# A change to a kernel

A Trainium2 kernel in raw Bass. Each change is traced through the code before it is run; then its result is given, and at the end why.

## The inputs

From the reference program:

~~~python
kernel_name = 'mk_adaln_ffn_d2_seqx_r4_3f4676'
~~~

The reference program's inputs, by name, type and shape:

~~~text
x: float32 [2, 1024, 256]
fside_16xSxS_0: float32 [16, 1024, 1024]
cond_64: float32 [2, 64]
mask_BxS_bk0: bool [2, 1024]
L0_cond_g_in: float32 [256]
L0_cond_null_attn_bias: float32 [16]
L0_cond_Wq: float32 [256, 1024]
L0_cond_Wkv: float32 [256, 128]
L0_cond_Wo: float32 [1024, 256]
L0_cond_g_out: float32 [256]
L0_ffn_weight: float32 [256, 256]
L1_cond_wt: float32 [8, 256]
L1_cond_wg: float32 [8, 64]
L1_cond_w_gate: float32 [8, 256, 128]
L1_cond_w_up: float32 [8, 256, 128]
L1_cond_w_down: float32 [8, 128, 256]
L1_cond_sw_gate: float32 [256, 256]
L1_cond_sw_up: float32 [256, 256]
L1_cond_sw_down: float32 [256, 256]
L1_ffn_ln1_weight: float32 [256]
L1_ffn_ln1_bias: float32 [256]
L1_ffn_ln2_weight: float32 [256]
L1_ffn_ln2_bias: float32 [256]
L1_ffn_qkv_weight: float32 [384, 256]
L1_ffn_proj_weight: float32 [256, 256]
L1_ffn_router_weight: float32 [8, 256]
L1_ffn_moe_w1: float32 [8, 256, 512]
L1_ffn_moe_w2: float32 [8, 512, 256]
~~~

## The kernel

This version passes the check below. Parts that the changes do not touch are left out, as marked.

~~~python
import concourse.bass as bass
from concourse import mybir
from contextlib import ExitStack
F32 = mybir.dt.float32
F32R = mybir.dt.float32r
BF16 = mybir.dt.bfloat16
U8 = mybir.dt.uint8
I32 = mybir.dt.int32
ALU = mybir.AluOpType
ACT = mybir.ActivationFunctionType
AX = mybir.AxisListType
P = 128
B, S, D = 2, 1024, 256
# ... lines 14 to 19 left out
CW = 512
# ... lines 21 to 27 left out
KV, HD = 4, 16
# ... lines 29 to 46 left out
COUPLES = GROUP // B
# ... lines 48 to 93 left out
        self.before = sbuf(st, "rt_before", [P, P], BF16)
# ... lines 95 to 109 left out
        self.earlier = sbuf(st, "rt_earlier", [1, E, E])
# ... lines 111 to 139 left out
def first_rows(nc, rt, count):
    return nc.values_load_multi_w_load_instructions(rt.row_of[0:1, 0:count], engines=[mybir.EngineType.SP], min_val=0,
# ... lines 142 to 215 left out
class GroupedTable:
# ... lines 217 to 220 left out
        self.before = sbuf(st, "gt_before", [P, GROUPS])
# ... lines 222 to 257 left out
    def turn(self, pe, ident, rows_ps, experts_ps):
        pe.transpose(rows_ps, self.entry[:, 0:1], ident)
        return pe.transpose(experts_ps, self.entry[:, 1:2], ident)
# ... lines 261 to 284 left out
def feed_forward_stage(nc, block, sbuf, psum, sem, aps, keep, inputs, weights, routing, routed_rows, scattered):
    xs, yacc, ident, ident_bf, xT_hi, xT_lo, power4, words_ready, w1_lo_ready, summed = keep
# ... lines 287 to 291 left out
    with ExitStack() as st:
# ... lines 293 to 301 left out
        earlier = room[:, GROUP * D:GROUP * D + GROUPS * E * E].rearrange("p (g e f) -> p g e f", e=E, f=E)
# ... lines 303 to 310 left out
        x1T = [sbuf(st, f"ff_x1T{i}", [P, DC, CW]) for i in range(2)]
# ... lines 312 to 317 left out
        slope = [sbuf(st, f"sh_slope{i}", [P, CW]) for i in range(2)]
        h = [sbuf(st, f"sh_h{i}", [P, CW]) for i in range(2)]
        h_hi = [sbuf(st, f"sh_h_hi{i}", [P, CW], F32R) for i in range(HBUFS)]
        h_lo = [sbuf(st, f"sh_h_lo{i}", [P, CW], F32R) for i in range(HBUFS)]
        zt_ps = psum(st, "zt_ps", [P, 2, DC, P])
        f_ps = psum(st, "f_ps", [P, 2, D])
        x_ps = psum(st, "x_ps", [P, CW])
        logits_ps = psum(st, "logits_ps", [P, CW])
        counts_ps = psum(st, "counts_ps", [P, CW])
        g_ps = [psum(st, "sh_g_ps", [P, CW])[:], zt_ps[:].rearrange("p t c n -> p (t c n)")]
        u_ps = [psum(st, "sh_u_ps", [P, CW])[:], f_ps[:].rearrange("p t d -> p (t d)")]
# ... lines 329 to 332 left out
        rows_ps, experts_ps = (counts_ps[0:1, CW // 2 + P * i:CW // 2 + P * (i + 1)] for i in range(2))
# ... lines 334 to 425 left out
        def _(dve):
# ... lines 427 to 466 left out
            def low(g, c):
                dve.wait_ge(hi_ready, DC * g + c + 1)
                cols = slice(CW * g, CW * g + CW)
# ... lines 470 to 607 left out
        def _(act):
# ... lines 609 to 627 left out
            def high(g, c):
                act.wait_ge(x1T_ready, DC * g + c + 1)
                act.activation(xT_hi[:, c, CW * g:CW * g + CW], x1T[g % 2][:, c, :], ACT.Copy).then_inc(hi_ready, 1)
# ... lines 631 to 732 left out
        def _(pe):
            def turn_z(g, half):
# ... lines 735 to 737 left out
                for t in range(2):
                    for c in range(DC):
                        last = pe.transpose(zt_ps[:, t, c, :], v[g % VBUFS][:, 2 * half + t, P * c:P * c + P], ident)
# ... lines 741 to 750 left out
            def turn_x(g, c):
                pe.wait_ge(x1_ready, 2 * g + 2)
                wait(pe, x1T_ready, DC * g + c)
                for t in range(GROUP):
                    last = pe.transpose(x_ps[:, P * t:P * t + P], xs[:, GROUP * g + t, P * c:P * c + P], ident)
# ... lines 756 to 764 left out
            def count(b):
# ... lines 766 to 770 left out
            def up(s):
                x, i = divmod(s, HALVES)
                cols = slice(CW * x, CW * x + CW)
# ... lines 774 to 802 left out
            idle_products(pe, ident, x_ps[:], 12)
# ... lines 804 to 822 left out
            count(0)
# ... lines 824 to 829 left out
            count(1)
# ... lines 831 to 836 left out
            count(2)
# ... lines 838 to 840 left out
            count(3)
# ... lines 842 to 848 left out
            table.turn(pe, ident, rows_ps, experts_ps).then_inc(entries_turned, 1)
            up(7)
            down(2, 0)
            down(2, 1)
            down(3, 0)
            down(3, 1)
class FirstPair:
    def __init__(self, sbuf, st, rt, sems, summed):
        self.buffers = [rt.all_rows[:, NT - GROUP * (k + 1):NT - GROUP * k, 0:D] for k in range(TOP)]
        self.stats = sbuf(st, "pa_stats_first", [P, GROUP, 6])
        self.mv = sbuf(st, "pa_mv_first", [P, GROUP, 2])
        self.rstd = sbuf(st, "pa_rstd_first", [P, GROUP])
        self.shift = sbuf(st, "pa_shift_first", [P, GROUP])
        self.parts_in, self.added, self.step, self.var_ready, self.rstd_ready, self.shift_ready = sems
        self.summed = summed
    def gather(self, pool, rt, parts, g, k, up_ready, down_ready, begun):
        wait(pool, self.added[k], g)
        for j in range(GROUP):
            n = begun + (GROUP * (TOP * g + k) + j) // 2
            if j % 2 == 0:
                pool.wait_ge(up_ready, min(n + 2, (ROUTED + 1) // 2))
            else:
                pool.wait_ge(down_ready, min(n, (ROUTED + 1) // 2))
            pool.indirect_dma_start(self.buffers[k][:, j, :], None, parts[0:P * tiles_until(g), :],
                                    bass.IndirectOffsetOnAxis(ap=rt.parts_at[:, GROUP * g + j, k:k + 1], axis=0)).then_inc(self.parts_in[k], 16)
    def add(self, dve, yacc, g, k):
        if (g, k) == (0, 0):
            dve.wait_ge(self.summed, NT // 2)
        dve.wait_ge(self.parts_in[k], 16 * GROUP * (g + 1))
        if k:
            dve.wait_ge(self.added[0], g + 1)
        mine = yacc[:, GROUP * g:GROUP * (g + 1), :]
        dve.tensor_tensor(mine, mine, self.buffers[k], ALU.add).then_inc(self.added[k], 1)
    def moments(self, dve, yacc):
        dve.wait_ge(self.added[1], 1)
        for j in range(GROUP):
            last = dve.bn_stats(self.stats[:, j, :], yacc[:, j, :])
        last.then_inc(self.step, 1)
        dve.wait_ge(self.step, 1)
        for j in range(GROUP):
            last = dve.bn_aggr(self.mv[:, j, :], self.stats[:, j, :])
        last.then_inc(self.step, 1)
        dve.wait_ge(self.step, 2)
        dve.tensor_scalar(self.rstd[:], self.mv[:, :, 1], EPS, None, ALU.add).then_inc(self.var_ready, 1)
    def power(self, pool, power4):
        pool.wait_ge(self.var_ready, 1)
        pool.tensor_tensor(self.rstd[:], self.rstd[:], power4, ALU.pow).then_inc(self.rstd_ready, 1)
    def shifts(self, dve):
        dve.wait_ge(self.rstd_ready, 1)
        dve.scalar_tensor_tensor(self.shift[:], self.mv[:, :, 0], -1.0, self.rstd[:], ALU.mult, ALU.mult).then_inc(self.shift_ready, 1)
    def normalise(self, act, yacc, j):
        return act.activation(self.buffers[0][:, j, :], yacc[:, j, :], ACT.Identity, scale=self.rstd[:, j:j + 1], bias=self.shift[:, j:j + 1])
def pair_attention_stage(nc, block, sbuf, psum, sem, aps, keep, routing, routed_rows, parts, out):
    xs, yacc, ident, power4, w2, w2_hi, w_in, w_used, scattered, smalls, loaded, first, first_in, w_proj, done_sems, first_pair, words_ready, w_lo_ready, out_stored = keep
    ln1_w, ln1_b, ln2_w, ln2_b, w_qkv, w_router = smalls
    rt = routing
    SMALL = KV * HD
    SPLIT = [0, 1, 2, 3, 5, 7, 6, 4]
    with ExitStack() as st:
        late = {e: [w2_hi[:, e, GROUP * D * r:GROUP * D * (r + 1)].bitcast(F32) for r in range(2)] for e in (4, 5, 6, 7)}
        late_parts = {(g, k): late[e][r].rearrange("p (t d) -> p t d", d=D)
                      for (g, k), (e, r) in {(2, 0): (7, 0), (2, 1): (7, 1), (3, 0): (6, 0), (3, 1): (5, 0)}.items()}
        first_added, second_added = first_pair.added
        prod = late[6][1][:, 0:COUPLES * D].rearrange("p (i h d) -> p i h d", i=COUPLES, h=H)
        less = [late[6][1][:, COUPLES * (D + 2 * SMALL * r):COUPLES * (D + 2 * SMALL * (r + 1))].rearrange("p (i n) -> p i n", i=COUPLES)
                for r in range(2)]
        xh = [rt.all_rows[:, GROUP * g:GROUP * (g + 1), 0:D] for g in (GROUPS - 1, GROUPS - 2)]
        kv_first = [sbuf(st, f"pa_kv{r}", [P, COUPLES, 2 * SMALL])[:] for r in range(2)]
        qkv_second = [sbuf(st, f"pa_qkv{r}", [P, COUPLES, QKV]) for r in range(2)]
        stats, mv, rstd, shift = ([[kept[:] if norm == 0 and g == 0 and kept is not None else sbuf(st, f"pa_{n}{norm}_{g}", [P, GROUP] + size)[:]
                                    for g in range(GROUPS)] for norm in range(2)]
                                  for n, size, kept in (("stats", [6], first_pair.stats), ("mv", [2], first_pair.mv), ("rstd", [], first_pair.rstd),
                                                        ("shift", [], first_pair.shift)))
        lT = [late[4][0].rearrange("p (c n) -> p c n", c=DC), sbuf(st, "pa_lT", [P, DC, CW])[:]]
        l2T = late[4][1].rearrange("p (c n) -> p c n", c=DC)
        score = [sbuf(st, f"pa_score{r}", [P, COUPLES, B, H]) for r in range(2)]
        sums = [sbuf(st, f"pa_sums{r}", [P, COUPLES, H]) for r in range(2)]
        table_room = lT[1][0:1].rearrange("o c n -> o (c n)")
        rt.begun, rt.over, rt.tile_row = (table_room[:, ROUTED * E * i:ROUTED * E * (i + 1)].rearrange("o (n e) -> o n e", e=E)
                                          for i in range(3))
        gate = sbuf(st, "pa_gate", [P, GROUP, E])
# ... lines 930 to 936 stand in the diff
        logits = logits_ps[:, 0:GROUP * E].rearrange("p (j e) -> p j e", e=E)
        counts = logits_ps[:, GROUP * E:2 * GROUP * E].rearrange("p (j e) -> p j e", e=E)
        totals = logits_ps[:, 2 * GROUP * E:(2 * GROUP + 1) * E]
        names = ("step first_turned attn_turned second_turned lT_ready attnT_ready l2T_ready "
                 "kv_ready q_ready kv_read q_read first_ready scores_ready exp_ready attn_ready proj_ready ha_ready summed logits_ready "
                 "logits_read gate_exp_ready chosen_ready counted placed table_step table_ready slabs_ready stored padded w_hi_ready").split()
        (step, first_turned, attn_turned, second_turned, lT_ready, attnT_ready, l2T_ready,
         kv_ready, q_ready, kv_read, q_read, first_ready, scores_ready, exp_ready, attn_ready, proj_ready, ha_ready, summed, logits_ready,
         logits_read, gate_exp_ready, chosen_ready, counted, placed, table_step, table_ready, slabs_ready, stored, padded, w_hi_ready) = (
             sem("pa_" + n) for n in names)
        normed = [sem(f"pa_normed{norm}") for norm in range(2)]
        shift_ready = [first_pair.shift_ready, sem("pa_shift_ready1")]
        late_in = {at: sem("pa_late_in{}_{}".format(*at)) for at in late_parts}
        var_ready, rstd_ready = [first_pair.var_ready, sem("pa_var_ready1")], [first_pair.rstd_ready, sem("pa_rstd_ready1")]
        LOADS = 16 * 7
        def tiles_of(tiles, g):
            return tiles[:, GROUP * g:GROUP * (g + 1), :]
        def source(norm, g, j):
            return yacc[:, GROUP * g + j, :]
        def heads(ap):
            return ap.rearrange("p (k d) -> p k d", d=HD).unsqueeze(2).broadcast_to([P, KV, H // KV, HD])
        def by_kv(ap):
            return ap.rearrange("p (k r d) -> p k r d", k=KV, d=HD)
        def per_head(ap):
            return ap.rearrange("p (k r) -> p k r", k=KV).unsqueeze(3).broadcast_to([P, KV, H // KV, HD])
        def values(g, b, i):
            return qkv_second[g % 2][:, i, D + SMALL:QKV] if b else kv_first[g % 2][:, i, SMALL:2 * SMALL]
        @block.sync
        def _(sp):
            def load_expert(e):
                sp.dma_start(w2[:, e, :].bitcast(F32), aps["m2_w"][e]).then_inc(w_in[e // 2], 16)
            load_expert(2)
            load_expert(3)
            sp.wait_ge(second_added, GROUPS)
            for e in range(4, E):
                load_expert(e)
            sp.dma_start(out[T:OUT_ROWS, :].rearrange("(n p) d -> p n d", p=P),
                         rt.padding[:, 0:D].unsqueeze(1).broadcast_to([P, 1 + SPARES, D])).then_inc(stored, 16)
            tiles = out[0:T, :].rearrange("(n p) d -> p n d", p=P)
            for g in range(GROUPS):
                sp.wait_ge(summed, g + 1)
                for b in range(B):
                    at = slot(b, COUPLES * g)
                    sp.dma_start(tiles[:, QT * b + COUPLES * g:QT * b + COUPLES * (g + 1), :], xs[:, at:at + COUPLES, :]).then_inc(stored, 16)
            sp.wait_ge(slabs_ready, 1)
            store_padding(sp, nc, rt, routed_rows, padded)
            sp.wait_ge(table_ready, 1)
            at = first_rows(nc, rt, len(first))
            sp.wait_ge(stored, 16 * (1 + GROUPS * B))
            sp.wait_ge(padded, 16 * E)
            sp.wait_ge(scattered, 16 * NT * TOP)
            for k in range(len(first)):
                sp.dma_start(first[k], routed_rows[bass.ds(at[k], P), :]).then_inc(first_in[k], 16)
        @block.gpsimd
        def _(pool):
            def power(norm, g):
                pool.wait_ge(var_ready[norm], g + 1)
                pool.tensor_tensor(rstd[norm][g], rstd[norm][g], power4, ALU.pow).then_inc(rstd_ready[norm], 1)
            def gather(g, k, j, behind=None):
                if behind:
                    pool.wait_ge(*behind)
                pool.indirect_dma_start(late_parts[g, k][:, j, :], None, parts[0:P * tiles_until(g), :],
                                        bass.IndirectOffsetOnAxis(ap=rt.parts_at[:, GROUP * g + j, k:k + 1], axis=0)).then_inc(late_in[g, k], 16)
            def scatter(g):
                pool.wait_ge(placed, g + 1)
                scatter_rows(pool, rt, range(GROUP * g, GROUP * (g + 1)), routed_rows, scattered)
            runs = [k for k, number in enumerate(done_sems) if k == 0 or number != done_sems[k - 1] + 1] + [len(done_sems)]
            gather(2, 0, 0)
            gather(2, 0, 1)
            gather(2, 0, 2)
            gather(2, 0, 3)
            power(0, 1)
            gather(2, 1, 0, (first_turned, 2))
            gather(2, 1, 1, (kv_ready, 1))
            gather(2, 1, 2, (q_ready, 1))
            gather(2, 1, 3, (first_turned, 4))
            for k, stores in enumerate(out_stored):
                pool.wait_ge(stores, 16 * (((ROUTED + 1) // 2 + len(out_stored) - 1 - k) // len(out_stored)))
            for begin, end in zip(runs, runs[1:]):
                pool.sem_clear(range(done_sems[begin], done_sems[end - 1] + 1))
# ... lines 1017 to 1037 left out
        def _(dve):
# ... lines 1039 to 1059 left out
            def differences(g):
                dve.wait_ge(q_read, g + 1)
                dve.wait_ge(kv_read, g + 1)
                dve.tensor_tensor(less[g % 2][:], kv_first[g % 2], qkv_second[g % 2][:, :, D:QKV], ALU.subtract).then_inc(step, steps.up())
            def products(g):
                dve.wait_ge(step, steps.here(0))
                for i in range(COUPLES):
                    last = dve.tensor_tensor(by_kv(prod[:, i].rearrange("p h d -> p (h d)")), by_kv(qkv_second[g % 2][:, i, 0:D]),
                                             heads(less[g % 2][:, i, 0:SMALL]), ALU.mult)
# ... lines 1069 to 1083 left out
            def weigh(g):
                dve.wait_ge(step, steps.here(0))
                for i in range(COUPLES):
                    last = dve.tensor_tensor(by_kv(prod[:, i].rearrange("p h d -> p (h d)")), heads(less[g % 2][:, i, SMALL:2 * SMALL]),
# ... lines 1088 to 1217 left out
        def _(act):
# ... lines 1219 to 1245 left out
            def keys_values(g):
                act.wait_ge(kv_ready, g + 1)
                wait(act, attn_ready, g - 1)
                act.activation(kv_first[g % 2], kv_ps, ACT.Copy).then_inc(kv_read, 1)
# ... lines 1250 to 1253 left out
            def first_rows_out(g):
                act.wait_ge(first_turned, DC * (g + 1))
                act.wait_ge(kv_read, g + 1)
# ... lines 1257 to 1312 left out
            first_rows_out(2)
            weights_high(2)
            queries(3)
            turned_attn(2, 0)
            turned_attn(2, 1)
            second_norm(1, 0)
            second_norm(1, 1)
            exponentials(3)
            first_rows_out(3)
            weights_high(3)
            turned_attn(3, 0)
            turned_attn(3, 1)
            gate_exponentials(1)
            weights_high(4)
            normalise(1, 2)
            second_norm(2, 0)
            second_norm(2, 1)
            weights_high(5)
            gate_exponentials(2)
            normalise(1, 3)
            second_norm(3, 0)
            second_norm(3, 1)
            weights_high(6)
            gate_exponentials(3)
            weights_high(7)
        @block.tensor
        def _(pe):
            def turn_first(g, c, read=None):
                pe.wait_ge(normed[0], g + 1)
                if read:
                    pe.wait_ge(*read)
                for j in range(GROUP):
                    last = pe.transpose(x_ps[c][:, P * j:P * j + P], xh[g % 2][:, j, P * c:P * c + P], ident)
                last.then_inc(first_turned, 1)
            def turn_attn(g, c, read):
                pe.wait_ge(attn_ready, g + 1)
                pe.wait_ge(first_ready, g + 1)
                pe.wait_ge(*read)
                for j in range(GROUP):
                    last = pe.transpose(x_ps[c][:, P * j:P * j + P], xh[g % 2][:, j, P * c:P * c + P], ident)
                last.then_inc(attn_turned, 1)
            def turn_second(g, c, read):
                pe.wait_ge(normed[1], g + 1)
                pe.wait_ge(*read)
                for j in range(GROUP):
                    last = pe.transpose(x_ps[c][:, P * j:P * j + P], rt.all_rows[:, GROUP * g + j, P * c:P * c + P], ident)
                last.then_inc(second_turned, 1)
            def keys_values(g):
                pe.wait_ge(lT_ready, DC * (g + 1))
                wait(pe, kv_read, g)
                for i in range(COUPLES):
                    for c in range(DC):
                        last = pe.matmul(kv_ps[:, i, :], lT[g % 2][:, c, P * i:P * i + P], w_qkv[:, c, D:QKV],
                                         start=(c == 0 and i == 0), stop=(c == DC - 1), skip_group_check=True)
                last.then_inc(kv_ready, 1)
            def queries(g):
                wait(pe, q_read, g)
                for i in range(COUPLES):
                    at = P * (COUPLES + i)
                    for c in range(DC):
                        last = pe.matmul(q_ps[:, i, 0:QKV], lT[g % 2][:, c, at:at + P], w_qkv[:, c, :], start=(c == 0), stop=(c == DC - 1))
                last.then_inc(q_ready, 1)
            def project(g):
                pe.wait_ge(attnT_ready, DC * (g + 1))
                wait(pe, ha_ready, g)
                for j in range(GROUP):
                    for c in range(DC):
                        last = pe.matmul(p_ps[:, j, :], lT[g % 2][:, c, P * j:P * j + P], w_proj[:, c, :], start=(c == 0 and j % 2 == 0),
                                         stop=(c == DC - 1), skip_group_check=True)
                last.then_inc(proj_ready, 1)
            def route(g, read=None):
                pe.wait_ge(l2T_ready, DC * (g + 1))
                if read:
                    pe.wait_ge(*read)
                for j in range(GROUP):
                    for c in range(DC):
                        last = pe.matmul(logits[:, j, :], l2T[:, c, P * j:P * j + P], w_router[:, c, :], start=(c == 0 and j == 0),
                                         stop=(c == DC - 1), skip_group_check=True)
                last.then_inc(logits_ready, 1)
            def count(g, read):
                pe.wait_ge(chosen_ready, g + 1)
                pe.wait_ge(*read)
# ... lines 1395 to 1414 stand in the diff
            queries(2)
# ... lines 1416 to 1421 stand in the diff
            turn_attn(2, 1, (lT_ready, 8))
            count(0, (logits_read, 1))
            turn_second(1, 0, (attnT_ready, 5))
            turn_second(1, 1, (attnT_ready, 6))
            project(2)
            route(1, (placed, 1))
            turn_attn(3, 0, (l2T_ready, 3))
            turn_attn(3, 1, (l2T_ready, 4))
            project(3)
# ... lines 1431 to 1440 stand in the diff
    ident, w_hi, w_lo, rows, rows_in, yacc, power4, out_stored, words_ready, w1_lo_ready, summed, located, first_pair, second_loads = keep
    SUMMED = NT // 2
    w2, w2_in, smalls, loaded, aps = second_loads
    W2_AT = {1: 0, 4: 1}
    ADD_AT = {14: (0, 0), 16: (0, 1), 18: (1, 0)}
    MOMENTS_AT = 16
    GATHER_AT = 10
    rt = routing
    UP = 2 * M1
    W1 = DC * UP
    COUPLES = [range(i, min(i + 2, ROUTED)) for i in range(0, ROUTED, 2)]
    N = len(COUPLES)
    AHEAD = 3
    R = len(rows)
    STORES = BUFS // 2
    READ_AT = range(4, 8)
    with ExitStack() as st:
        x_hi = [sbuf(st, f"m1_x_hi{i}", [P, 2, DC, P], F32R) for i in range(2)]
        x_lo = [sbuf(st, f"m1_x_lo{i}", [P, 2, DC, P], F32R) for i in range(2)]
        slope = [sbuf(st, f"m1_slope{i}", [P, 2, P]) for i in range(2)]
        leaky = slope
        h = [sbuf(st, f"m1_h{i}", [P, 2, P]) for i in range(2)]
        h_hi = [sbuf(st, f"m1_h_hi{i}", [P, 2, P], F32R) for i in range(2)]
        h_lo = [sbuf(st, f"m1_h_lo{i}", [P, 2, P], F32R) for i in range(2)]
        y = [rt.all_rows[:, i, 0:D] for i in range(BUFS)]
        shift = sbuf(st, "m1_shift", [P, NT, TOP])
        steps_up = sbuf(st, "m1_steps_up", [P, ENTRIES])
        locating = sem("m1_locating")
        above = first_pair.buffers[0].rearrange("p t (r q) -> p t r q", q=ENTRIES)
        x_ps = [psum(st, f"m1_x_ps{i}", [P, 2, DC, P]) for i in range(2)]
        u_ps = [psum(st, f"m1_u_ps{i}", [P, 2, 2, P]) for i in range(2)]
        h_ps = [psum(st, f"m1_h_ps{i}", [P, CW])[:, 0:2 * P].rearrange("p (m n) -> p m n", m=2) for i in range(2)]
        o_ps = [psum(st, f"m1_o_ps{i}", [P, 2, D]) for i in range(2)]
        x_turned, x_hi_ready, x_lo_ready, up_ready, slope_ready, leaky_ready, h_ready, h_turned, h_hi_ready, h_lo_ready, down_ready, scaled = (
            sem("m1_" + n) for n in ("x_turned", "x_hi_ready", "x_lo_ready", "up_ready", "slope_ready", "leaky_ready", "h_ready",
                                     "h_turned", "h_hi_ready", "h_lo_ready", "down_ready", "scaled"))
        @block.sync
        def _(sp):
            def read_rows(tiles):
                at.extend(nc.values_load_multi_w_load_instructions(rt.row_of[0:1, tiles.start:tiles.stop], engines=[mybir.EngineType.SP],
                                                                   min_val=0, max_val=E * SLAB + P * (SPARES - 1))[1])
            at = []
            read_rows(range(R, R + BUFS))
            sp.wait_ge(summed, SUMMED)
            for tile, name in smalls:
                sp.dma_start(tile, aps[name] if name[:2] == "ln" else aps[name].rearrange("(c p) o -> p c o", p=P)).then_inc(loaded, 16)
            read_rows(range(R + BUFS, R + 2 * BUFS))
            for n, tiles in enumerate(COUPLES):
                sp.wait_ge(scaled, tiles.stop)
                k = tiles.start % BUFS
                sp.dma_start(parts[P * tiles.start:P * tiles.stop, :].rearrange("(m p) d -> p m d", p=P),
                             rt.all_rows[:, k:k + len(tiles), 0:D]).then_inc(out_stored[n % STORES], 16)
                for i in tiles:
                    if i + R < ROUTED:
                        sp.dma_start(rows[i % R], routed_rows[bass.ds(at[i], P), :]).then_inc(rows_in[i % R], 16)
                if n in READ_AT:
                    read_rows(range(R + 2 * BUFS + 2 * (n - READ_AT[0]), min(R + 2 * BUFS + 2 * (n - READ_AT[0]) + 2, ROUTED)))
        @block.gpsimd
        def _(pool):
            def tiles_stored(count):
                couples = (count + 1) // 2
                for k in range(STORES):
                    wait(pool, out_stored[k], 16 * ((couples + STORES - 1 - k) // STORES))
            pool.wait_ge(located, 1)
            tiles_stored(tiles_until(0))
            first_pair.gather(pool, rt, parts, 0, 0, up_ready, down_ready, GATHER_AT)
            first_pair.gather(pool, rt, parts, 0, 1, up_ready, down_ready, GATHER_AT)
            tiles_stored(tiles_until(1))
            first_pair.gather(pool, rt, parts, 1, 0, up_ready, down_ready, GATHER_AT)
            first_pair.power(pool, power4)
            first_pair.gather(pool, rt, parts, 1, 1, up_ready, down_ready, GATHER_AT)
            tiles_stored(tiles_until(2))
            pool.wait_ge(scaled, ROUTED)
        @block.scalar
        def _(act):
            act.wait_ge(words_ready, 1)
            of = experts(nc, rt, mybir.EngineType.Activation)
            def features(n):
                if n >= N:
                    return
# ... lines 1521 to 1630 left out
        def _(pe):
# ... lines 1632 to 1635 left out
            def turn_rows(n):
# ... lines 1637 to 1639 left out
                for m, i in enumerate(COUPLES[n]):
                    pe.wait_ge(rows_in[i % R], 16 * (i // R + 1))
                    for c in range(DC):
                        last = pe.transpose(x_ps[n % 2][:, m, c, :], rows[i % R][:, P * c:P * c + P], ident)
# ... lines 1644 to 1658 left out
            def turn_hidden(n):
# ... lines 1660 to 1663 left out
                for m in range(len(COUPLES[n])):
                    last = pe.transpose(h_ps[n % 2][:, m, :], h[n % 2][:, m, :], ident)
# ... lines 1666 to 1687 left out
def second_mixture_stage(nc, block, sbuf, psum, sem, keep, ln, routing, routed_rows, target):
    ident, w_hi, w_lo, rows, rows_in, y, words_ready, w_lo_ready = keep
# ... lines 1690 to 1693 left out
    with ExitStack() as st:
# ... lines 1695 to 1700 left out
        x_ps = [psum(st, f"m2_x_ps{i}", [P, CW])[:, 0:D].rearrange("p (c n) -> p c n", c=DC) for i in range(2)]
        u_ps = [psum(st, f"m2_u_ps{i}", [P, FC, P]) for i in range(2)]
        h_ps = [psum(st, f"m2_h_ps{i}", [P, FC, P]) for i in range(2)]
        o_ps = [psum(st, f"m2_o_ps{i}", [P, CW]) for i in range(2)]
# ... lines 1705 to 1799 left out
        def _(pe):
# ... lines 1801 to 1803 left out
            def turn_rows(i):
# ... lines 1805 to 1808 left out
                for c in range(DC):
                    last = pe.transpose(x_ps[i % 2][:, c, :], rows[i % BUFS][:, P * c:P * c + P], ident)
# ... lines 1811 to 1823 left out
            def turn_hidden(i):
# ... lines 1825 to 1828 left out
                for f in range(FC):
                    last = pe.transpose(h_ps[i % 2][:, f, :], h[i % 2][:, f, :], ident)
# ... lines 1831 to 1905 left out
def idle_products(pe, ident, bank, count):
    for _ in range(count):
        pe.matmul(bank[:, 0:2 * P], ident, ident.unsqueeze(1).broadcast_to([P, 2, P]), start=True, stop=True)
def apart(eng, marks):
    eng.sem_inc(marks, 1)
def wait(eng, sem, value):
    if isinstance(value, int) and value <= 0:
        return
    eng.wait_ge(sem, value)
# ... lines 1915 to 1951 left out
def attention_stage(nc, sbuf, psum, sem, bias, keep):
    ident, xnT, xs, x, x_again, yacc, wq_all, k_hi, k_lo, values, wo, neg_null, null_wo, tiles, bias_in, bias_ready, q_in = keep
    with ExitStack() as st:
# ... lines 1955 to 1970 left out
        s_ps = [psum(st, f"s_ps{i}", [P, CW]) for i in range(2)]
        t_ps = [psum(st, f"t_ps{i}", [P, CW]) for i in range(3)]
        o_ps = [psum(st, f"o_ps{i}", [P, CW])[:, 0:2 * P] for i in range(2)]
# ... lines 1974 to 1994 left out
        def ends_at(n):
# ... lines 1996 to 1998 left out
            row, k, count = x.slots[i]
            return (x, row) if k + count == row.blocks else None
        with nc.Block(no_gpsimd_drain=True) as block:
# ... lines 2002 to 2064 left out
            def _(act):
                def high(n):
# ... lines 2067 to 2069 left out
                    row, k, count = x.slots[i]
                    wait(act, pv_done, n - 2)
                    act.wait_ge(turn_ready, n + 1)
                    act.activation(pT_hi[n % 3][:, 0:count, :], t_ps[TURNS["slot", n] % 3][:, 0:2 * P * count], ACT.Copy).then_inc(hi_out, 1)
# ... lines 2074 to 2129 left out
            def _(dve):
                def scores(g, i):
                    x = ALL[g]
                    row, h, c = x.chunks[i]
                    first, count = row.chunks[c]
                    e = RING["s", g, i]
                    cols = slice(P * first, P * (first + count))
# ... lines 2137 to 2148 left out
                    dve.tensor_tensor_reduce(probs_row(x, row, h)[:, 1 + P * first:1 + P * (first + count)], s_ps[e % 2][:, 0:P * count],
# ... lines 2150 to 2161 left out
                def low(n):
# ... lines 2163 to 2165 left out
                    row, k, count = x.slots[i]
                    dve.wait_ge(hi_out, n + 1)
                    dve.tensor_tensor(pT_lo[n % 3][:, 0:count, :], t_ps[TURNS["slot", n] % 3][:, 0:2 * P * count].rearrange("p (n q) -> p n q", n=count),
                                      pT_hi[n % 3][:, 0:count, :].bitcast(F32), ALU.subtract).then_inc(t_read, 1)
# ... lines 2170 to 2202 left out
            def _(pe):
                def scores(g, i):
                    x = ALL[g]
                    row, h, c = x.chunks[i]
                    first, count = row.chunks[c]
                    e = RING["s", g, i]
                    cols = slice(S * x.batch + P * first, S * x.batch + P * (first + count))
# ... lines 2210 to 2213 left out
                    pe.matmul(s_ps[e % 2][:, 0:P * count], q_hilo[x.set][h][:, mine], k_hi[:, cols], start=True, stop=False)
                    pe.matmul(s_ps[e % 2][:, 0:P * count], q_one[x.set][h][:, mine], k_lo[:, cols], start=False, stop=True).then_inc(s_ready, 1)
# ... lines 2216 to 2231 left out
                def turn(n):
# ... lines 2233 to 2235 left out
                    row, k, count = x.slots[i]
# ... lines 2237 to 2240 left out
                    for m in range(count):
                        for h in range(2):
                            last = pe.transpose(t_ps[at % 3][:, P * (2 * m + h):P * (2 * m + h) + P],
                                                probs_row(x, row, h)[:, 1 + P * (k + m):1 + P * (k + m) + P], ident)
                    last.then_inc(turn_ready, 1)
                    if (n + 1) % UNIT_SLOTS == 0:
# ... lines 2247 to 2250 left out
                        for unit in range(2):
                            last = pe.transpose(t_ps[at % 3][0:H, P * unit:P * unit + P], null_w[r % 2][:, unit, :], ident)
                        last.then_inc(null_turned, 1)
                def weigh(n):
                    x, i = slot_of(n)
                    row, k, count = x.slots[i]
# ... lines 2257 to 2259 left out
                    for m in range(count):
# ... lines 2261 to 2295 left out
def program(nc, x, bias, cond, mask, g_in, nab, Wq, Wkv, Wo, out, routed_rows, parts, **aps):
    outer = ExitStack()
    with outer:
# ... lines 2299 to 2302 left out
        def psum(stack, name, shape, dt=F32):
            return stack.enter_context(nc.psum_tensor(name, shape, dt))
# ... lines 2305 to 2310 left out
        ident = sbuf(outer, "ident", [P, P])
# ... lines 2312 to 2315 left out
        ff_loaded, x_again = (outer.enter_context(nc.semaphore(n)) for n in ("ff_loaded", "x_again"))
# ... lines 2317 to 2331 left out
        with ExitStack() as st:
# ... lines 2333 to 2351 left out
            turn = [psum(st, f"turn{i}", [P, CW]) for i in range(2)]
            kps = [psum(st, f"kps{i}", [P, CW]) for i in range(2)]
            vps = [psum(st, f"vps{i}", [P, CW])[:, 0:4 * VN].rearrange("p (t n) -> p t n", n=VN) for i in range(2)]
            qps = psum(st, "qps", [P, CW])[:, 0:2 * P]
            nwps = psum(st, "nwps", [P, CW])
# ... lines 2357 to 2369 left out
            with nc.Block(no_gpsimd_drain=True) as block:
# ... lines 2371 to 2391 left out
                def _(act):
                    def turned_out(g):
                        for c in range(DC):
                            act.wait_ge(turned, DC * g + c + 1)
                            act.activation(xnT[:, c, CW * g:CW * g + CW], turn[c][:], ACT.Copy,
                                           scale=gcol[:, c:c + 1]).then_inc(xnT_ready, 1)
                    def keys_high(g):
                        act.wait_ge(k_ready, g + 1)
                        act.activation(k_hi[:, CW * g:CW * g + CW], kps[g % 2][:], ACT.Copy).then_inc(khi_ready, 1)
# ... lines 2401 to 2430 left out
                def _(pool):
                    pool.memset(ident[:], 0.0).then_inc(zeroed, 1)
# ... lines 2433 to 2435 left out
                    pool.affine_select(out=ident[:], in_=ident[:], compare_op=ALU.not_equal, fill=1.0, base=0,
# ... lines 2437 to 2455 left out
                def _(dve):
# ... lines 2457 to 2480 left out
                    def keys_low(g):
                        dve.wait_ge(khi_ready, g + 1)
                        cols = slice(CW * g, CW * g + CW)
# ... lines 2484 to 2548 left out
                def _(pe):
                    def turn_group(g):
                        pe.wait_ge(xh_ready, g + 1)
                        for c in range(DC):
                            if g:
                                pe.wait_ge(xnT_ready, DC * (g - 1) + c + 1)
                            for t in range(4):
                                last = pe.transpose(turn[c][:, P * t:P * t + P], xh[g][:, t, P * c:P * c + P], ident[:])
                            last.then_inc(turned, 1)
                    def keys(g):
# ... lines 2559 to 2561 left out
                        for c in range(DC):
                            last = pe.matmul(kps[g % 2][:], wk[:, c, :], xnT[:, c, CW * g:CW * g + CW],
                                             start=(c == 0), stop=(c == DC - 1))
                        last.then_inc(k_ready, 1)
                    def values_and_null_scores(g):
                        if g >= 2:
                            pe.wait_ge(v_read, g - 1)
                        for t in range(4):
                            for c in range(DC):
                                last = pe.matmul(vps[g % 2][:, t, :], xnT[:, c, CW * g + P * t:CW * g + P * t + P], wvn[:, c, :],
# ... lines 2572 to 2590 left out
                    idle_products(pe, ident[:], turn[1][:], 12)
# ... lines 2592 to 2619 left out
        attention_stage(nc, sbuf, psum, sem, bias, (ident[:], xnT, xs, x, x_again, yacc, wq_all, k_hi, k_lo, values, wo, neg_null, null_wo, tiles, bias_in, bias_ready, q_in))
# ... lines 2621 to 2628 left out
        with later:
            set_up = sem("set_up")
            with nc.Block(no_gpsimd_drain=True) as block:
# ... lines 2632 to 2635 left out
                def _(dve):
                    dve.memset(power4[:], -0.5).then_inc(set_up, 1)
                    dve.tensor_copy(ident_bf[:], ident[:]).then_inc(set_up, 1)
# ... lines 2639 to 2656 left out
            with nc.Block(no_gpsimd_drain=True) as block:
                with first:
# ... lines 2659 to 2664 left out
                    with ExitStack() as turned:
                        xT_hi = sbuf_high(turned, "xT_hi", [P, DC, T], F32R)
                        xT_lo = sbuf_high(turned, "xT_lo", [P, DC, T], F32R)
                        feed_forward_stage(nc, block, sbuf_high, psum, sem, aps, (xs, yacc, ident[:], ident_bf[:], xT_hi, xT_lo, power4[:],
# ... lines 2669 to 2672 left out
                    first_mixture_stage(nc, block, sbuf, psum, sem, (ident[:], w1_hi, w1, rows, rows_in, yacc, power4[:], out_stored,
# ... lines 2674 to 2677 left out
                with ExitStack() as second:
# ... lines 2679 to 2681 left out
                    pair_attention_stage(nc, block, sbuf, psum, sem, aps, (xs, yacc, ident[:], power4[:], w2, w2_hi, w_in, 32, second_scattered,
# ... lines 2683 to 2685 left out
                    second_mixture_stage(nc, block, sbuf, psum, sem, (ident[:], w2_hi, w2, rows, rows_in, [yacc[:, i, :] for i in range(BUFS)],
# ... lines 2687 to 2746 left out
~~~

## The check

Each version is built for the chip and then run in the instruction-level simulator with its race detector on. The run must end, and the outputs must be finite and agree with the reference within bounds. A version can fail by a data race, a semaphore race, a deadlock, NaN or inf, wrong values, a read of memory that it has not written, or a refusal by the build. The simulator fills memory that was never written with NaN and refuses most reads of bytes that still belong to an earlier tile.

## Change 1, to the kernel above

~~~diff
--- before.py
+++ after.py
@@ -930,7 +930,9 @@
         row = sbuf(st, "pa_row", [P, GROUP])
         above, more = (sbuf(st, "pa_" + n, [P, GROUP, E, E]) for n in ("above", "more"))
         x_ps = [psum(st, f"pa_x_ps{c}", [P, CW]) for c in range(DC)]
-        kv_ps = psum(st, "pa_kv_ps", [P, CW])[:, 0:2 * SMALL * COUPLES].rearrange("p (i n) -> p i n", i=COUPLES)
+        kv_bank = psum(st, "pa_kv_ps", [P, CW])
+        idle = kv_bank[:, CW - 2 * P:CW]
+        kv_ps = kv_bank[:, 0:2 * SMALL * COUPLES].rearrange("p (i n) -> p i n", i=COUPLES)
         q_ps = psum(st, "pa_q_ps", [P, COUPLES, CW])
         p_ps = psum(st, "pa_p_ps", [P, GROUP, D])
         logits_ps = psum(st, "pa_logits_ps", [P, CW])
@@ -1395,20 +1397,26 @@
                 count_chosen(pe, rt, counts, totals, GROUP).then_inc(counted, 1)
             turn_first(0, 0)
             turn_first(0, 1)
+            idle_products(pe, ident, idle, 2)
             keys_values(0)
             queries(0)
+            idle_products(pe, ident, idle, 2)
             turn_first(1, 0, (lT_ready, 1))
             turn_first(1, 1, (lT_ready, 2))
+            idle_products(pe, ident, idle, 3)
             keys_values(1)
             queries(1)
             turn_attn(0, 0, (lT_ready, 3))
             turn_attn(0, 1, (lT_ready, 4))
+            idle_products(pe, ident, idle, 1)
             project(0)
+            idle_products(pe, ident, idle, 1)
             turn_attn(1, 0, (attnT_ready, 1))
             turn_attn(1, 1, (attnT_ready, 2))
             project(1)
             turn_first(2, 0, (attnT_ready, 3))
             turn_first(2, 1, (attnT_ready, 4))
+            idle_products(pe, ident, idle, 1)
             keys_values(2)
             turn_second(0, 0, (lT_ready, 5))
             turn_second(0, 1, (lT_ready, 6))
@@ -1416,6 +1424,7 @@
             route(0)
             turn_first(3, 0, (l2T_ready, 1))
             turn_first(3, 1, (l2T_ready, 2))
+            idle_products(pe, ident, idle, 3)
             keys_values(3)
             queries(3)
             turn_attn(2, 0, (lT_ready, 7))
@@ -1431,10 +1440,13 @@
             count(1, (logits_read, 2))
             turn_second(2, 0, (attnT_ready, 7))
             turn_second(2, 1, (attnT_ready, 8))
+            idle_products(pe, ident, idle, 2)
             route(2, (placed, 2))
+            idle_products(pe, ident, idle, 6)
             turn_second(3, 0, (l2T_ready, 5))
             count(2, (logits_read, 3))
             turn_second(3, 1, (l2T_ready, 6))
+            idle_products(pe, ident, idle, 1)
             route(3, (placed, 3))
             count(3, (logits_read, 4))
 def first_mixture_stage(nc, block, sbuf, psum, sem, keep, routing, routed_rows, parts):
~~~

### Trace

**Step 1. The hunks in order.**
- Allocation: the tensor `"pa_kv_ps"` `[P, CW]` is named `kv_bank`. `kv_ps` is the same front slice as before, and `idle = kv_bank[:, CW - 2 * P:CW]` names the tail. No new PSUM tensor.
- PE program, first group: `idle_products` of 2 before `keys_values(0)`, 2 after `queries(0)`, 3 before `keys_values(1)`, 1 before and 1 after `project(0)`, 1 before `keys_values(2)`.
- PE program, middle: 3 before `keys_values(3)`.
- PE program, tail: 2 before `route(2, ...)`, 6 after it, 1 before `route(3, ...)`.
- No semaphore, loop bound, SBUF tensor or wait is added or removed.

**Step 2. Sizes.** `SMALL = KV * HD` = 4·16 = 64. A group of `GROUP` transposes of width P fills `x_ps` of CW = 512 columns, which fits GROUP = 4; with `B` = 2, `COUPLES` = 2. `kv_ps` takes 2·64·2 = 256 columns, 0 to 255. `idle` takes 512 − 256 = 256 to 511. The products write `bank[:, 0:2 * P]`, exactly 256 columns, so the slice is in bounds and shares no column with `kv_ps`. `[P, 512]` fp32 is 2048 bytes, one bank: both slices lie in the same bank, on all four quadrants.

**Step 3. Are the operands legal?** `ident` is `[128, 128]` fp32 in SBUF; the moving operand is `ident` broadcast to `[P, 2, P]`, 256 columns, and the output is fp32 in PSUM. `idle_products(pe, ident, x_ps[:], 12)` has the same form in the feed-forward stage. The call passes an access pattern and the helper slices it again, as it does with `x_ps[:]`. `ident` was written in an early block. Nothing to refuse here.

**Step 4. Do the accumulate bits break a sum?** `start=True` in an idle product clears the written-bits of the whole bank, those of `kv_ps` included. `keys_values` issues its four matmuls together, `start=(c == 0 and i == 0)`, with no idle product in between; the next round starts with its own clear. Bits are cleared, not data, so finished sums stay. Values are safe, and nobody reads columns 256 to 511, so no NaN question arises either.

**Step 5. The first two products.** They follow `turn_first(0, 1)`, before any matmul into `kv_ps`. ACT cannot read `kv_ps` yet: `act.wait_ge(kv_ready, g + 1)` needs 1. The previous tenant of the bank belongs to the first mixture stage. If allocation follows the printed order, the third bank there is `m1_u_ps0`. The lines that read it last are left out, so nothing is concluded from them.

**Step 6. The two products after `queries(0)`.** Which instruction on another engine can be in this bank then? PE order: `keys_values(0)` ends with `last.then_inc(kv_ready, 1)`; `queries(0)` begins with `wait(pe, q_read, 0)`, and `wait` returns at once for a value ≤ 0; its four matmuls go to `q_ps`; then two writes to `idle`. ACT: `act.wait_ge(kv_ready, 1)`, `wait(act, attn_ready, -1)` (skipped), then `act.activation(kv_first[0], kv_ps, ACT.Copy).then_inc(kv_read, 1)`. From kv_ready = 1 on, the ACT read and the idle writes are both free to run.

Does any PE wait lie between that stands for kv_read ≥ 1? The only wait on it is `wait(pe, kv_read, g)` in `keys_values`: for g = 0 it is skipped, for g = 1 it comes after these two products. So there is none. The read and the write are unordered, in one bank and the same quadrants.

**Step 7. Do disjoint columns excuse it?** The Trainium skill's PSUM page says that a TensorE write and a ScalarE read in the same bank and quadrant at the same time raise a collision error even at disjoint columns of the bank, and that the guard has to be by bank and quadrant, not by address. The kernel itself keeps that rule in `logits_ps`: `count(0, (logits_read, 1))` writes `counts`, disjoint from `logits`, only after the logits are read, and `route(1, (placed, 1))` waits the other way round.

By time, `queries(0)` occupies PE for a while and ACT may well be done; but that is duration, with no semaphore behind it, and ACT may arrive late from its own queue.

**Step 8. The three products before `keys_values(1)`.** In front stand `turn_first(1, 0, (lT_ready, 1))` and `turn_first(1, 1, (lT_ready, 2))`, plus `normed[0]` ≥ 2. `lT_ready` = 2 was already needed by `keys_values(0)`, before kv_ready rose. On the printed lines `normed[0]` gives no tie to kv_read. These three stand open against the same read.

**Step 9. The products around `project(0)`.** By then `keys_values(1)` has passed kv_read ≥ 1 and raised kv_ready to 2; ACT's second read follows. `turn_attn(0, ...)` waits attn_ready ≥ 1, first_ready ≥ 1 and lT_ready ≥ 3, 4. `first_rows_out(0)` needs kv_read ≥ 1 only. No printed wait requires kv_read ≥ 2, so the second read is not shown to be ordered.

**Step 10. Later products.** Before `keys_values(2)`, PE has needed attn_ready ≥ 2, and `differences(1)` waits kv_read ≥ 2 on the way: ordered. Before `keys_values(3)`, the waits of `turn_first(3, ...)` are l2T_ready and normed; a tie to kv_read ≥ 3 would lie in omitted lines. In the tail, `turn_attn(3, ...)` needed first_ready ≥ 4, behind kv_read ≥ 4, so the 2, 6 and 1 products meet no reader.

**Step 11. Deadlock?** The added instructions wait on nothing and increment nothing, so semaphore counts are unchanged. No cycle can come from them.

**Step 12. Weighing.** Space, operands, bits and counts hold. What remains is the earliest unordered pair: the idle products after `queries(0)` against ACT's copy of `kv_ps`, repeated before `keys_values(1)`. The forecast is that the race detector reports a PSUM bank conflict there. The remaining doubt is whether it judges PSUM by bank or by column; judged by column only, the version would pass.

Verdict before the run: it fails with a data race (chance of passing: 27 in 100).

### Result

The version failed with a data race.

~~~text
PsumBankConflict: PSUM bank conflict (core 0): Activation READ(pa_kv_ps) and the earlier PE WRITE(pa_kv_ps) both use PSUM bank 2, partitions 0-31, and nothing orders them: the earlier instruction is PE instruction #4437 and engine Activation is only synchronized with PE instructions through #4431.
Prior Instruction I-18891 :  PE Matmult out=[dt.float32@pa_kv_ps_set+256:[[512, 128], [1, 256]]] in=[dt.float32@ident_set:[[128, 128], [0, 2], [1, 128]], dt.float32@ident_set:[[128, 128], [1, 128]]] start_tensor_calc=True stop_tensor_calc=True tile_size=(128, 128) tile_position=(0, 0) 
Current Instruction I-18704 : ACT Activation wait:S[pa_kv_ready]>=1 out=[dt.float32@pa_kv0_set:[[256, 128], [1, 256]]] in=[dt.float32@pa_kv_ps_set:[[512, 128], [1, 256]], 0, 1, 0] func=ActivationFunctionType.Copy  update:S[pa_kv_read]++1
~~~

## Trying a fix

Step 6 found it: PE #4437 is an idle write after `queries(0)`, at `pa_kv_ps` +256; Activation's `kv_ready` ≥ 1 copy reads bank 2, synchronized only through #4431. Each group not shown to be ordered gets a `kv_read` wait first: 1 there, 2 before `project(0)`, 3 before `keys_values(3)`.

~~~diff
--- before.py
+++ after.py
@@ -1401,4 +1401,5 @@
             keys_values(0)
             queries(0)
+            pe.wait_ge(kv_read, 1)
             idle_products(pe, ident, idle, 2)
             turn_first(1, 0, (lT_ready, 1))
@@ -1409,4 +1410,5 @@
             turn_attn(0, 0, (lT_ready, 3))
             turn_attn(0, 1, (lT_ready, 4))
+            pe.wait_ge(kv_read, 2)
             idle_products(pe, ident, idle, 1)
             project(0)
@@ -1425,4 +1427,5 @@
             turn_first(3, 0, (l2T_ready, 1))
             turn_first(3, 1, (l2T_ready, 2))
+            pe.wait_ge(kv_read, 3)
             idle_products(pe, ident, idle, 3)
             keys_values(3)
~~~

The three waits put every exposed idle write behind the copy of its round; the later copy waits on a later `kv_ready`. The risk is deadlock. The first copy needs PE only through #4431, and the third wait merely precedes the same wait in `keys_values(3)`. The second could block only if ACT needs `project(0)` before its second copy, which is unlikely. The tail is behind `first_ready` 4. A conflict with another tenant is a small remaining risk. Chance of passing: 88 in 100.

The patched version passed the check.

The run confirms that the three waits together clear the conflict and that none of them deadlocks; the patched version was not run on a chip. It is a cure: the copy itself raises `kv_read`, and all the products stay. PE gives up running them beside ACT's copy. No run tested the second and third waits alone. The forecast's "unlikely" for `project(0)`, and its tail resting on `first_ready`, lean on left-out lines.

## Why change 1 failed

The rule comes from the Trainium skill's PSUM page: engines conflict by bank and quadrant, even at disjoint columns. Before the change, the only printed PE writer of that bank in this stage was `keys_values`, and its `wait(pe, kv_read, g)` stands before each overwrite.

A run on the chip would go wrong if the two overlap in time: that page reports a collision error and mostly wrong data for the reader. The overlap itself is not run.

The trace in hindsight. The forecast was right. Step 6 decided it, with step 7 supplying the bank rule. Step 9's "No printed wait requires kv_read ≥ 2" is too wide: `differences(1)` waits for 2, as step 10 says; it holds only for the waits cited ahead of the `project(0)` products. The result settles step 12's doubt: the check goes by bank, since the columns are disjoint.

The further pairs of steps 8 and 9 are not shown by a run of their own. The patched version closes them with its waits for 1 and for 2, and puts its wait for 3 at the place step 10 left open, before `keys_values(3)`. Step 10 rests partly on left-out lines, those raising `attn_ready` and `first_ready`. Step 5's bank order fits the reported bank.

To carry over. When filler matmuls are put into the unused columns of a PSUM bank, check that each is ordered, before or after, against every other engine's read or write of that bank and quadrant, since disjoint columns give no protection.
